# A change to a kernel

A Trainium2 kernel in raw Bass. Each change is traced through the code before it is run; then its result is given, and at the end why.

## The inputs

From the reference program:

~~~python
kernel_name = 'mk_cond_seq_d4_seqx_r4_57fb8c'
~~~

The reference program's inputs, by name, type and shape:

~~~text
x: float32 [2, 1024, 256]
cond_1024: float32 [2, 256]
L0_cond_Wm: float32 [256, 1536]
L0_cond_bm: float32 [1536]
L0_cond_Lam_re: float32 [64]
L0_cond_Lam_im: float32 [64]
L0_cond_B_re: float32 [64, 256]
L0_cond_B_im: float32 [64, 256]
L0_cond_C_re: float32 [256, 64]
L0_cond_C_im: float32 [256, 64]
L0_cond_D_diag: float32 [256]
L0_cond_log_step: float32 [64]
L0_cond_Wc: float32 [256, 512]
L0_cond_bc: float32 [512]
L0_cond_W1: float32 [256, 1024]
L0_cond_b1: float32 [1024]
L0_cond_W2: float32 [1024, 256]
L0_cond_b2: float32 [256]
L1_cond_norm1_w: float32 [256]
L1_cond_film1_w: float32 [256, 512]
L1_cond_film1_b: float32 [512]
L1_cond_q_w: float32 [256, 256]
L1_cond_q_b: float32 [256]
L1_cond_k_w: float32 [256, 256]
L1_cond_k_b: float32 [256]
L1_cond_v_w: float32 [256, 256]
L1_cond_v_b: float32 [256]
L1_cond_proj_w: float32 [256, 256]
L1_cond_proj_b: float32 [256]
L1_cond_norm2_w: float32 [256]
L1_cond_film2_w: float32 [256, 512]
L1_cond_film2_b: float32 [512]
L1_cond_mlp_w1: float32 [256, 1024]
L1_cond_mlp_b1: float32 [1024]
L1_cond_mlp_w2: float32 [1024, 256]
L1_cond_mlp_b2: float32 [256]
L2_cond_ln_g: float32 [256]
L2_cond_ln_b: float32 [256]
L2_cond_W1: float32 [256, 256]
L2_cond_b1: float32 [256]
L2_cond_W2: float32 [256, 8192]
L2_cond_b2: float32 [8192]
L3_cond_ln_g: float32 [256]
L3_cond_ln_b: float32 [256]
L3_cond_Wg: float32 [256, 256]
L3_cond_bg: float32 [256]
L3_cond_Wb: float32 [256, 256]
L3_cond_bb: float32 [256]
L3_cond_Wqkv: float32 [768, 256]
L3_cond_bqkv: float32 [768]
L3_cond_Wp: float32 [256, 256]
L3_cond_bp: float32 [256]
L3_cond_W1: float32 [1024, 256]
L3_cond_b1: float32 [1024]
L3_cond_W2: float32 [256, 1024]
L3_cond_b2: float32 [256]
~~~

## The kernel

This version passes the check below. Parts that the changes do not touch are left out, as marked.

~~~python
from contextlib import ExitStack
import numpy as np
import concourse.bass as bass
from concourse import mybir
F32 = mybir.dt.float32
BF16 = mybir.dt.bfloat16
F32R = mybir.dt.float32r
I32 = mybir.dt.int32
ALU = mybir.AluOpType
ACT = mybir.ActivationFunctionType
AX_X = mybir.AxisListType.X
P = 128
B, T, D = 2, 1024, 256
KB = D // P
NT = T // P
HALF = 512
NC = T // HALF
TPC = HALF // P
TWO = NT // 2
FF = 4 * D
NF = FF // P
S5 = 64
HEADS, HD = 16, 16
GH = 4
NG = HEADS // GH
RANK = 8
LR = 4 * RANK * D
LCH = 1024
# ... lines 29 to 32 left out
TERMS = [(0, 0), (0, 1), (1, 0)]
# ... lines 34 to 37 left out
NPART = 2
KFULL = KSTK + NPART
UNIT = GH * TPC
# ... lines 41 to 50 left out
NTURN = 3
# ... lines 52 to 57 left out
PU, PM, P1, P2, P3 = range(0, 10, 2)
NPAR = 10
VC = dict(norm1=0, norm2=2, ln3_g=4, ln3_b=6, q_b=8, k_b=10, q3_b=12, k3_b=14, D=16, b1=18, mb1=26,
          lam_re=34, lam_im=35, log_step=36)
NVC = 37
BV, BP, MB2, BV3, BP3, B20 = range(6)
GA, GF, S3, B3 = range(4)
NTILE = NC * NF
# ... lines 66 to 82 left out
SCHED = [("nr", 0), ("nn", 0), ("gk", 0), ("ba", 0), ("n0", 0), ("sx", 1), ("bu", 0), ("gg", 0), ("sq", 1), ("cg", 0), ("as", 0), ("bu", 1), ("gr", 0), ("gg", 1),
         ("an", 0), ("nn", 1), ("ya", 0), ("n0", 1), ("ad", 0), ("gc", 0), ("cg", 1), ("y0", 0), ("yn", 0), ("ad", 1), ("bu", 2),
         ("ad", 2), ("ws", 0), ("bu", 3), ("yn", 1), ("gk", 1), ("lr", 0), ("bg", 0), ("ma", 0), ("ya", 1), ("lr", 1),
         ("y0", 1), ("mb", 0)]
FIRST = mlps(0, "m", {0: [None, ("ws", 1), ("yn", 2), ("yn", 3), None, ("lr", 2)], 4: [("lr", 3)], 6: [("gb", 0)],
                      8: [None, None, None, ("lr", 4)], 11: [("lr", 5)], 13: [("lr", 6)], 16: [None, None, None, ("lr", 7)]},
             {NTILE - 1: [("h0", 0)], B * NTILE - 6: [("wt", 0)], B * NTILE - 5: [("wh", 0)], B * NTILE - 4: [("wv", 0)],
              B * NTILE - 3: [("n1", 0)]})
SCHED += FIRST[1:] + [("h0", 1)]
# ... lines 92 to 103 stand in the diff
def turn_step(m):
    return NT * m + (UNIT - LEAD) // 2 + 1
TURN = {turn_step(m): m for m in range(1, NUNIT)}
SOLO = turn_step(NUNIT - 1) + 1
for j in range(QJOBS):
    SCHED += [("qk3", QJOBS + j), ("mx", EARLY)]
    EARLY += 1
    if EARLY >= UNIT + 2 and ("tm", 0) not in SCHED:
        SCHED.append(("tm", 0))
# ... lines 113 to 132 left out
def turned(b, stage):
    return [(b, stage, h, k) for h in range(NC) for k in range(KB)]
# ... lines 135 to 144 left out
def act_jobs(stage, b):
    if stage in ("n0", "m", "n1", "n2", "x2", "n3"):
        return turned(b, stage)
    if stage in ("ma", "mb"):
# ... lines 149 to 151 left out
    if stage in ("gg", "ba", "gr", "gc", "gk", "lr"):
        return [(b, stage)]
    if stage in ("u0", "u1"):
        b, i = divmod(b, NTILE)
        return [(b, "h" + stage[1], i // NF, i % NF)]
    if stage in ("wt", "wv"):
# ... lines 158 to 160 left out
    if stage in ("att", "az", "ao"):
        jobs = []
        for kind, x in attention(stage):
            jobs += {"s": [], "v": [(b, "v1", x)], "t": [(b, "p", x, i) for i in range(2)], "o": [(b, "o", x)]}.get(kind, [])
# ... lines 165 to 167 left out
    if stage == "qk3":
        b, j = divmod(b, QJOBS)
        k, r = divmod(j, 2 * NC)
        side, c = divmod(r, NC)
        return [(b, "qk3", side, c, k)]
# ... lines 173 to 179 stand in the diff
    return []
def split_jobs(stage, b):
    return act_jobs(stage, b) if stage in ("m", "ma", "mb", "n2", "u0", "u1") else []
def dve_jobs(stage, b):
    if stage == "bu":
# ... lines 185 to 188 left out
    if stage in ("hd", "hx"):
        return [(b, stage)]
    if stage in ("d0", "d1"):
# ... lines 192 to 195 left out
def max_jobs(stage, n):
    if stage == "mx":
        return [("max", n)]
    if stage == "step":
        turn = [("turn", TURN[n])] if n in TURN else []
        return turn + [("max", LEAD + 2 * n + i) for i in range(2) if LEAD + 2 * n + i < NMAX]
    return [("turn", n)] if stage == "tm" else []
def number(jobs_of):
    jobs = [j for stage, b in SCHED for j in jobs_of(stage, b)]
    return {j: n for n, j in enumerate(jobs)}
def order(*stages):
    return {x: n for n, x in enumerate(x for x in SCHED if x[0] in stages)}
# ... lines 208 to 214 stand in the diff
def build(nc, I, out):
    AJ, DJ, SJ, MJ = number(act_jobs), number(dve_jobs), number(split_jobs), number(max_jobs)
    AE = evacuations(AJ)
    NORM = order("n0", "y0", "h0", "pr", "f2", "end")
    BY_DVE = {x: n for n, x in enumerate(x for x in NORM if x != ("n0", 1))}
    PRE = order("y0", "h0", "pr", "f2")
    NORMED = order("h0", "pr", "f2")
    halves_done = [("nn", b, h) for tag, b in SCHED if tag == "nn" for h in range(NC)]
# ... lines 223 to 225 left out
    with ctx:
        def sb(name, shape, dt=F32):
            return ctx.enter_context(nc.sbuf_tensor(name, shape, dt))
        def sem(name):
            return ctx.enter_context(nc.semaphore(name))
        with ExitStack() as halves:
            def half(name, n):
                return halves.enter_context(nc.sbuf_tensor(name, [P, n], F32R))
            XSR = half("XSR", B * KB * T)
# ... lines 235 to 237 left out
        with ExitStack() as rounded:
            def at(name, start, shape):
                n = int(np.prod(shape[1:]))
                with ExitStack() as room:
                    if start:
                        room.enter_context(nc.sbuf_tensor(f"BEFORE_{name}", [P, start], F32))
                    return room.enter_context(nc.sbuf_tensor(name, shape, F32R))
            R0, XN0, WA0, C20 = 8192, 33024, 37120, 41216
            STKR = at("STKR", R0, [P, NPLACE * 4096])
            PARTS = [at(f"PARTS{u}", o, [P, 2, 2, HALF]) for u, o in enumerate((XN0, WA0))]
            WAR = at("WAR", WA0, [P, 4, KB, D])
            C2R = at("C2R", C20, [P, T])
            S2R = at("S2R", C20 + T, [P, T])
            NMT = at("NMT", C20, [UNIT, NPART, P])
            ONES = at("ONES", C20 + NPART * P, [P, 32])
            VR = at("VR", R0, [P, 2, NT * D])
# ... lines 254 to 259 stand in the diff
        R = sb("R", [P, 20736])
        X = sb("X", [P, B, NT, D])
        XN = sb("XN", [P, B, NT, D])
        WA = sb("WA", [P, 4, KB, D])
        WQ3 = sb("WQ3", [P, 3, KB, D])
        WP3 = sb("WP3", [P, KB, D])
        C2 = sb("C2", [P, T])
        S2 = sb("S2", [P, T])
# ... lines 268 to 270 left out
        DG = sb("DG", [P, B, KB, P])
        BC = sb("BC", [P, 6, D])
# ... lines 273 to 275 left out
        PAR = sb("PAR", [P, B, NPAR * KB])
        LA = sb("LA", [P, B, 2, KB, RANK])
        LB = sb("LB", [P, B, 2, D])
        ident = sb("ident", [P, P])
# ... lines 280 to 282 left out
        RST = sb("RST", [P, B, NT])
# ... lines 284 to 286 left out
        SM = sb("SM", [P, B, NT])
# ... lines 288 to 341 left out
        XTR = XSR[:, :].rearrange("p (b k t) -> p b k t", b=B, k=KB)
        WQKV = [[a.rearrange("p (k n) -> p k n", k=KB), WAR[:, w]]
                for w, a in enumerate((C2R[:, KB * D:T], S2R[:, KB * D:T], C2R[:, 0:KB * D]))]
        WVT = C2[:, 0:KB * D].rearrange("p (k n) -> p k n", k=KB)
        VBC = S2[:, 0:KB * P].rearrange("p (k m) -> p k m", k=KB)
        X2T = [flat(XN[:, 1]).rearrange("p (k t) -> p k t", k=KB), XT[:, 1]]
        GT = R[:, 14336:16384].rearrange("p (k t) -> p k t", k=KB)
        Y8 = R[:, 13824:13824 + 2 * QTOK].rearrange("p (s t) -> p s t", s=2)
        STK = STKR[:, :].rearrange("p (s w j t) -> p s w j t", s=NPLACE, w=2, j=JJ)
        QS, KS = STK[:, :, 0], STK[:, :, 1]
        PB = R[:, 12288:16384].rearrange("p (s j q) -> p s j q", s=2, j=GH)
# ... lines 353 to 359 stand in the diff
            return PARTS[j % NPARTS // 2][:, j % 2]
        PA = ctx.enter_context(nc.psum_tensor("PA", [P, 4, HALF], F32))
        PD = ctx.enter_context(nc.psum_tensor("PD", [P, 4, HALF], F32))
        PDF = PD[:, :, :].rearrange("p s q -> p (s q)").rearrange("p (s q) -> p s q", s=2)
        DR = nc.dram_tensor("qk_terms", [B, KB, 2, P, len(TERMS), T], F32, kind="Internal").ap()
# ... lines 365 to 379 left out
        s_w3in = sem("last_attention_weights_in")
# ... lines 381 to 415 left out
        s_afull = sem("act_bank_full")
        s_aev = sem("act_bank_evacuated")
        s_aevd = sem("act_bank_evacuated_by_dve")
        s_dfull = sem("dve_bank_full")
# ... lines 420 to 436 left out
        s_qkh = sem("scores_operands_high_ready")
        s_vhi = sem("v_high_ready")
        s_ph = sem("probs_turned_high_ready")
        s_sfull = sem("scores_full")
        s_max1 = sem("scores_max")
# ... lines 442 to 447 stand in the diff
        s_stack = [sem(f"group_stack_in{g}") for g in range(B * NG)]
        s_mfull = sem("maxpass_full")
        s_mred = sem("maxpass_reduced")
        s_nmc = sem("negmax_joined")
        s_nmrow = [sem(f"negmax_rows{m % 4}") for m in range(4)]
# ... lines 453 to 468 left out
        def evacuated(e, *job):
            by_dve, n = AE[AJ[job]]
            e.wait_ge((s_aev, s_aevd)[by_dve], n)
        def slot(gg):
            return (NPLACE - 1, 0, 1)[gg % NSLOT]
        def nmrow_in(e, m):
            e.wait_ge(s_nmrow[m % 4], 16 * NPART * JJ * (m // 4 + 1))
        def qk3_job(j):
            return act_jobs("qk3", j)[0]
        def store_parts(e, j):
            b, _, side, c, k = qk3_job(j)
# ... lines 480 to 482 left out
            e.dma_start(DR[b, k, side, :, both:both + 2, q], parts(j).bitcast(F32)).then_inc(full, 16)
            e.dma_start(DR[b, k, side, :, again, q], parts(j)[:, 0].bitcast(F32)).then_inc(full, 16)
# ... lines 485 to 497 left out
        def _(sp):
# ... lines 499 to 523 left out
            sp.dma_start(BC[:, :, :], I["bc"].partition_broadcast(P)).then_inc(s_bin, 16)
# ... lines 525 to 531 left out
            for n in range(NLCH + 2):
                if n < NLCH:
                    if n >= 2:
                        sp.wait_ge(s_afull, AJ[(n - 2, "lr")] + 1)
# ... lines 536 to 540 left out
                if n >= 2:
# ... lines 542 to 544 left out
                    for b in range(B):
                        src = LRO[b:P:GCOL, i % 2, :]
                        if which < 2:
                            k, p0 = divmod(part // RANK, P)
                            dst = LA[p0:p0 + LCH // RANK, b, which, k, :]
                            src = src.rearrange("a (p r) -> a p r", r=RANK)
                        else:
                            r0 = part // D
                            dst = LB[r0:r0 + LCH // D, b, which - 2, :]
                        sp.dma_start(dst, src).then_inc(s_lrst[i % 2], 16)
# ... lines 555 to 563 left out
            sp.dma_start(WQ3[:, :, :, :], I["wqkv3"]).then_inc(s_w3in, 16)
            sp.dma_start(WP3[:, :, :], kp(I["wp3"])).then_inc(s_w3in, 16)
            sp.wait_ge(s_afull, AJ[(1, "h0", NC - 1, NF - 1)] + 1)
            sp.dma_start(W12[:, 0].rearrange("p (k n) -> p k n", k=KB), kp(I["w1_1"])).then_inc(s_w1in[1], 16)
            sp.wait_ge(s_dfull, DJ[(1, "w20", NT - 1)] + 1)
# ... lines 569 to 627 left out
        def _(po):
# ... lines 629 to 660 left out
            po.sem_inc(s_decay, 1)
# ... lines 662 to 718 left out
            def last_norm_rows(_):
# ... lines 720 to 727 left out
                po.sem_inc(s_last, 1)
# ... lines 729 to 740 left out
            def x2(b):
# ... lines 742 to 745 left out
                po.wait_ge(s_dfull, DJ[(1, "w21", NT - 1)] + 1)
                for a in range(B):
                    po.memset(VP[a][:, :, :, HD:2 * HD], 0.0).then_inc(s_vp, 1)
                    po.wait_ge(s_vp, 2 * a + 1)
                    po.memset(VP[a][:, :, :, HD:HD + 1], float(D) ** 0.5).then_inc(s_vp, 1)
            def qk3(j):
# ... lines 752 to 754 left out
            def heads_out(m):
# ... lines 756 to 759 left out
                po.dma_start(SUMD, uo[HD:P:32, :]).then_inc(s_sumout, 16)
                po.wait_ge(s_sumout, 16 * (m + 1))
                po.dma_start(RS, SUMD.rearrange("j (a x) -> (j a) x", x=UNIT)).then_inc(s_sumin, 16)
                po.wait_ge(s_recip, m + 1)
                po.dma_start(RECD.rearrange("j (a x) -> (j a) x", x=UNIT), RSR).then_inc(s_recout, 16)
# ... lines 765 to 770 left out
                po.tensor_tensor(HN, uo, SUMS, ALU.mult).then_inc(s_hn, 1)
                po.wait_ge(s_hn, m + 1)
                for j in range(GH):
                    k, r = divmod((g * GH + j) * HD, P)
                    po.dma_start(XT[r:r + HD, b, k, c * HALF:(c + 1) * HALF], HN[32 * j:32 * j + HD, :]
                                 ).then_inc(s_hin[b][c], 16)
# ... lines 777 to 782 stand in the diff
                            prebias(b, t, BC[:, BP3, :])
                if kt == 0 and 1 <= m < NUNIT - 1:
                    heads_out(m - 1)
            run({"nn": lambda b: None if b else first_rstd("n0", b), "sx": first_sums, "sq": first_squares, "bg": gated_bias, "as": ada_rstd, "gb": last_norm_rows, "bu": bu, "y0": lambda b: first_rstd("y0", b),
                 "d0": prebias_in_mlp(0, lambda b: BG[:, b, :]), "h0": normed("h0", 1e-6, rms=True), "att": att,
                 "pr": normed("pr", 1e-6, rms=True), "d1": prebias_in_mlp(1, lambda b: BC[:, MB2, :]), "x2": x2,
                 "f2": normed("f2", 1e-5), "qk3": qk3, "step": step, "end": normed("end", 1e-5)})
        @block.scalar
        def _(act):
# ... lines 792 to 798 left out
            act.activation(COLB[:, :, :].rearrange("p n b -> p (n b)"), PD[:, 2, 0:NCB * B], ACT.Copy).then_inc(s_cbe, 1)
            seen = [0]
            def bank(*job):
                n = AJ[job]
                while AE[seen[0]][0]:
                    seen[0] += 1
                assert n == seen[0], (job, n, seen)
                seen[0] += 1
                act.wait_ge(s_afull, n + 1)
                return PA[:, n % 4, :]
            def full_bank(*job):
                n = AJ[job]
                act.wait_ge(s_afull, n + 1)
                return PA[:, n % 4, :]
            def half_normalised(b, h):
                for t in range(h * TPC, (h + 1) * TPC):
                    i = act.activation(XN[:, b, t, :], X[:, b, t, :], ACT.Identity, bias=NB[:, b, t:t + 1],
                                       scale=RST[:, b, t:t + 1])
# ... lines 817 to 821 left out
            def first_rows(_):
                n = GCOL * len(GROUPS[0])
                act.wait_ge(s_rowf, 1)
                act.activation(GR[0][0:n], PD[0:n, 0, :], ACT.Copy).then_inc(s_rowe, 1)
# ... lines 826 to 841 left out
            def gate_rows(tag, u):
                def f(b):
                    act.activation(GB[:, b, u:u + 2, :].rearrange("p s d -> p (s d)"), bank(b, tag), ACT.Copy).then_inc(s_aev, 1)
                return f
            def grouped_rows(b):
                act.activation(GR[1], bank(b, "gr"), ACT.Copy).then_inc(s_aev, 1)
            def state_maps(b):
                act.activation(BA[:, :, :, :].rearrange("p s k n -> p (s k n)"), bank(b, "ba"), ACT.Copy).then_inc(s_aev, 1)
            def lr(n):
                if n >= 2:
                    act.wait_ge(s_lrst[n % 2], 16 * B * (n // 2))
                act.activation(LRO[:, n % 2, :], bank(n, "lr")[:, 0:LG], ACT.Copy).then_inc(s_aev, 1)
# ... lines 854 to 860 left out
            def high_weights(n):
                layer, w = divmod(n, 2)
                if layer == 0:
                    act.wait_ge(s_dfull, DJ[(w, "y0", TWO - 1)] + 1)
                else:
                    act.wait_ge(s_sfull, B * NT)
                act.wait_ge((s_w1in, s_w2in)[w][layer], 16)
                act.activation(WH[layer][w], W12[:, w], ACT.Copy).then_inc(s_whigh, 1)
            def modulated_tile(stage, p, layer):
                def f(b):
                    if stage == "ma":
                        act.wait_ge(s_par, 2)
                    for job in act_jobs(stage, b):
                        q = p * KB + job[3]
                        dst = tile_to_split(layer, job)
                        act.activation(dst, bank(*job), ACT.Identity,
                                       bias=PAR[:, b, q + KB:q + KB + 1], scale=PAR[:, b, q:q + 1]).then_inc(s_aev, 1)
                return f
            def modulated(stage, p):
                def f(b):
                    if stage == "n0" and b == 0:
                        act.wait_ge(s_par, 1)
                    for h in range(NC):
                        for k in range(KB):
                            q = p * KB + k
# ... lines 886 to 891 stand in the diff
                        for k in range(KB):
                            act.activation(dst(b)[:, k, h * HALF:(h + 1) * HALF], bank(b, stage, h, k), func).then_inc(s_aev, 1)
                return f
            def hidden(stage, func, bias, layer):
                def f(part):
                    for b, tag, c, f_ in act_jobs(stage, part):
                        dst = tile_to_split(layer, (b, tag, c, f_))
                        act.activation(dst, bank(b, tag, c, f_), func, bias=vec(bias, f_)).then_inc(s_aev, 1)
                return f
            def qk(b):
                for name, dst in (("q", QT), ("k", KT)):
                    for c in range(NC):
                        for k in range(KB):
                            act.activation(dst[0][:, k, c * HALF:(c + 1) * HALF], full_bank(b, name, c, k), ACT.Identity,
                                           bias=vec(name + "_b", k)).then_inc(s_qkh, 1)
            def probs(b, t):
                act.wait_ge(s_nmax, b * NT + t + 1)
                act.activation(PX[:, t % 2, :], PDF[:, t % 2, :], ACT.Exp, bias=NMS[:, b, t:t + 1],
                               scale=float(D) ** -0.5, accum_out=SM[:, b, t:t + 1]).then_inc(s_exp1, 1)
# ... lines 911 to 922 left out
            def qk3(j):
                b, tag, side, c, k = qk3_job(j)
                if j >= NPARTS:
                    parts_stored(act, j - NPARTS)
                act.activation(parts(j)[:, 0], full_bank(b, tag, side, c, k), ACT.Identity,
                               bias=vec(("q3_b", "k3_b")[side], k)).then_inc(s_hi, 1)
            def rank_rows(tag, s):
                def f(b):
                    act.activation(Y8[:, s, :], bank(b, tag)[:, 0:QTOK], ACT.Copy).then_inc(s_aev, 1)
                return f
            def g(b):
                for j in range(P // GCOL):
                    act.activation(GT[:, :, j * QTOK:(j + 1) * QTOK], bank(b, "g", j).rearrange("p (k t) -> p k t", k=KB),
                                   ACT.Gelu).then_inc(s_aev, 1)
            def copy_heads_out(m):
# ... lines 938 to 940 left out
                act.activation(UOS[m % 2], PA[:, 3, :], ACT.Copy).then_inc(s_uo, 1)
            def step(n):
                m, kt = divmod(n, NT)
                if n == 0:
                    act.wait_ge(s_afull, AJ[(1, "f2", TWO - 1)] + 1)
                if n >= 2:
                    act.wait_ge(s_pv, n - 1)
                for j in range(GH):
                    if j == 3 and kt == 0 and m >= 1:
                        copy_heads_out(m - 1)
                    e = n * GH + j
                    act.wait_ge(s_efull, e + 1)
                    act.activation(PB[:, n % 2, j, :], PA[:, e % NEB, :], ACT.Exp).then_inc(s_exp3, 1)
                if n == NSTEP - 1:
                    copy_heads_out(NUNIT - 1)
# ... lines 956 to 962 stand in the diff
            assert all(by_dve for by_dve, _ in AE[seen[0]:])
        @block.tensor
        def _(pe):
            def row_columns(o, row):
                for k in range(KB):
                    m = pe.transpose(o[:, k * B:(k + 1) * B], row[:, k * P:(k + 1) * P], ident[0:B, 0:B])
# ... lines 969 to 998 left out
            def gates(b):
# ... lines 1000 to 1003 left out
                repeated_row(o[:, D:2 * D], b, "gate_ff", D).then_inc(s_afull, 1)
            def last_rows(b):
                if b == 0:
                    pe.wait_ge(s_ctxb, 1)
                repeated_row(abank(b, "gk"), b, "gamma", HALF).then_inc(s_afull, 1)
            def state_maps(b):
# ... lines 1010 to 1014 left out
                m.then_inc(s_afull, 1)
            def grouped_rows(b):
                pe.wait_ge(s_win[2], 16)
                cond_rows(abank(b, "gr"), 1).then_inc(s_afull, 1)
            def grouped_columns(b):
                evacuated(pe, b, "gr")
                cond_columns(abank(b, "gc"), 1).then_inc(s_afull, 1)
            def hidden_rows(i):
                if i == 0:
                    pe.wait_ge(s_ada, 1)
                    row_columns(abank(0, "ad", 0), TR[1]).then_inc(s_afull, 1)
                elif i == 1:
# ... lines 1027 to 1031 left out
                    m.then_inc(s_afull, 1)
                else:
                    pe.wait_ge(s_gelu, 1)
                    row_columns(abank(0, "ad", 2), TR[3]).then_inc(s_afull, 1)
# ... lines 1036 to 1038 left out
            def bank(kind, jobs, seen, ps, ev, job, rows_):
                n = jobs[job]
                assert n == seen[0], (job, n, seen)
                seen[0] += 1
                if hold[kind]:
                    hold[kind]()
                    hold[kind] = None
                if n >= 4:
                    if kind == "a":
                        evacuated(pe, *AORDER[n - 4])
                    else:
                        pe.wait_ge(ev, n - 3)
                return ps[0:rows_, n % 4, :]
            def abank(*job, rows_=P):
                return bank("a", AJ, sa, PA, None, job, rows_)
            def dbank(*job, rows_=P):
                return bank("d", DJ, sd, PD, s_dev, job, rows_)
            def turn(stage, src, norm=None):
                def f(b):
                    for job in act_jobs(stage, b):
                        h, k = job[2:]
                        if k == 0:
                            if norm == "n0":
                                pe.wait_ge(s_xn0, FIRSTN_HALF[("nn", b, h)])
                            elif norm == "y0":
                                pe.wait_ge(s_xn0, FIRSTN_HALF[("yn", b, h)])
                            elif norm:
                                pe.wait_ge(s_xn, NORMED[(norm, b)] * NC + h + 1)
                            elif stage == "x2":
                                pe.wait_ge(s_dev, DJ[(b, "w21", (h + 1) * TPC - 1)] + 1)
                        o = abank(*job)
                        for t in range(TPC):
                            m = pe.transpose(o[:, t * P:(t + 1) * P], src(b)[:, h * TPC + t, k * P:(k + 1) * P], ident[:, :])
                        m.then_inc(s_afull, 1)
                return f
            def project(o, w, col, b, h, full):
                for k in range(KB):
                    m = pe.matmul(o, w[:, k, col:col + P], XT[:, b, k, h * HALF:(h + 1) * HALF],
                                  start=(k == 0), stop=(k == KB - 1))
                m.then_inc(full, 1)
            def xt_ready(b, stage, h):
                evacuated(pe, b, stage, h, KB - 1)
            def lr(n):
# ... lines 1082 to 1088 left out
                m.then_inc(s_afull, 1)
# ... lines 1090 to 1112 left out
            def up(stage, layer, src):
                parts = [a.rearrange("p (k n) -> p k n", k=KB) for a in (WH[layer][0], WL[0])]
                def f(part):
                    pe.wait_ge(s_wh, 2 * layer + 1)
                    for b, tag, c, f_ in act_jobs(stage, part):
                        pe.wait_ge(s_split, SJ[(b, src, c, KB - 1)] + 1)
                        o = abank(b, tag, c, f_)
                        terms = [(k, w, x) for k in range(KB) for w, x in TERMS]
# ... lines 1121 to 1125 left out
            def mlp_down(tag, hidden, layer):
                parts = [a.rearrange("p (f d) -> p f d", f=NF) for a in (WH[layer][1], WL[1])]
                def f(part):
# ... lines 1129 to 1139 left out
                    for t in range(TPC):
# ... lines 1141 to 1143 left out
                        if last:
                            m.then_inc(s_dfull, 1)
# ... lines 1146 to 1151 left out
            def wt(b):
# ... lines 1153 to 1157 left out
                m.then_inc(s_afull, 1)
# ... lines 1159 to 1161 left out
                m.then_inc(s_afull, 1)
            def wv(b):
# ... lines 1164 to 1169 left out
                m.then_inc(s_afull, 1)
# ... lines 1171 to 1173 left out
                m.then_inc(s_afull, 1)
            def qk(b):
                pe.wait_ge(s_whalf, 2)
                terms = [(k, w, x) for k in range(KB) for w, x in TERMS]
                for name, weights in zip("qk", WQKV):
                    for c in range(NC):
                        pe.wait_ge(s_half1, (b * NC + c + 1) * KB)
                        for k in range(KB):
# ... lines 1182 to 1186 left out
                            m.then_inc(s_afull, 1)
            def scores(b, t):
# ... lines 1189 to 1192 left out
                terms = [(k, q, x) for k in range(KB) for q, x in TERMS]
# ... lines 1194 to 1197 left out
                m.then_inc(s_sfull, 1)
            def values(b, j):
# ... lines 1200 to 1202 left out
                terms = [(k, w, x) for k in range(KB) for w, x in TERMS]
# ... lines 1204 to 1208 left out
                m.then_inc(s_afull, 1)
            def probs_turn(b, t):
                pe.wait_ge(s_exp1, b * NT + t + 1)
                for s in range(2):
# ... lines 1213 to 1216 left out
                    m.then_inc(s_afull, 1)
            def times_v1(b, t):
# ... lines 1219 to 1221 left out
                terms = [(kt, x, v) for kt in range(NT) for x, v in TERMS]
# ... lines 1223 to 1225 left out
                m.then_inc(s_afull, 1)
# ... lines 1227 to 1236 left out
            def down(tag, src, s, ready):
                def f(b):
# ... lines 1239 to 1246 left out
                    m.then_inc(s_afull, 1)
# ... lines 1248 to 1252 left out
            def g(b):
# ... lines 1254 to 1256 left out
                for k in range(KB):
                    for j, o in enumerate(banks):
# ... lines 1259 to 1261 left out
                        if k == KB - 1:
                            m.then_inc(s_afull, 1)
            def f2(b):
                evacuated(pe, b, "a2")
                banks = [abank(b, "f2", j) for j in range(TWO)]
                for u in range(2):
                    for j, o in enumerate(banks):
                        rows = slice(GCOL * j, GCOL * j + RANK)
                        m = pe.matmul(o[:, u * D:(u + 1) * D], Y8[rows, 1, u * P:(u + 1) * P], LB[rows, b, 1, :],
                                      start=True, stop=True)
                        if u == 1:
                            m.then_inc(s_afull, 1)
            def qk3(j):
# ... lines 1275 to 1290 stand in the diff
                if n >= 2:
                    pe.wait_ge(s_mred, n - 1)
                return n % 2 * 2
            def maxpass(n):
                m, r = divmod(n, UNIT)
                gg, c = divmod(m, NC)
                jj, r = divmod(r, UNIT // JJ)
# ... lines 1298 to 1318 left out
            def turn_max(m):
                pe.wait_ge(s_nmc, m + 1)
                o = pair_bank("turn", m)
                pe.transpose(PD[0:UNIT, o, 0:P], NMC[:, :], ident[:, :]).then_inc(s_mfull, 1)
# ... lines 1323 to 1376 left out
            def heads_turned(m):
# ... lines 1378 to 1381 left out
                i.then_inc(s_dfull, 1)
            def heads_back(m):
# ... lines 1384 to 1387 left out
                i.then_inc(s_dfull, 1)
# ... lines 1389 to 1396 left out
            def p3_first(part):
                b, j = divmod(part, TWO)
                c = j // (TWO // NC)
                if b:
                    heads_out_stored(pe, (B * NG - 2) * NC + c)
                    pe.wait_ge(s_dev, DJ[(NUNIT - NC + c, "hx")] + 1)
# ... lines 1403 to 1406 left out
            def p3(part):
                b, j = divmod(part, TWO)
                p3_half(held[-1], b, j, 1).then_inc(s_dfull, 1)
            run({"n0": turn("n0", lambda b: XN[:, b], "n0"), "ad": hidden_rows, "lr": lr, "bu": bu, "ya": y0("ya"), "y0": y0("y0"),
                 "gg": gates, "gk": last_rows, "nn": lambda b: None if b else first_columns(b), "ba": state_maps, "gr": grouped_rows, "gc": grouped_columns,
                 "ma": turn("ma", lambda b: XN[:, b], "y0"), "mb": turn("mb", lambda b: XN[:, b], "y0"),
                 "m": turn("m", lambda b: XN[:, b], "y0"), "u0": up("u0", 0, "m"), "d0": mlp_down("w20", "h0", 0),
                 "n1": turn("n1", lambda b: XN[:, b], "h0"), "wt": wt, "wv": wv, "qk": qk, "att": att("att"), "az": att("az"), "ao": att("ao"),
# ... lines 1415 to 1421 stand in the diff
        def _(ve):
            cnt = [0]
            def link(i):
                cnt[0] += 1
                i.then_inc(s_dstep, 1)
# ... lines 1427 to 1481 left out
            def normalise(stage, b, mean):
                for h in range(NC):
                    ve.wait_ge(s_rstd, NORM[(stage, b)] * NC + h + 1)
                    for t in range(h * TPC, (h + 1) * TPC):
                        if mean:
                            i = ve.tensor_scalar(XN[:, b, t, :], X[:, b, t, :], MV[:, b, t, 0:1], RST[:, b, t:t + 1],
                                                 ALU.subtract, ALU.mult)
                        else:
                            i = ve.tensor_scalar(XN[:, b, t, :], X[:, b, t, :], RST[:, b, t:t + 1], None, ALU.mult)
                    i.then_inc(s_xn, 1)
# ... lines 1492 to 1528 left out
            ve.scalar_tensor_tensor(BX[:, 3, :], BX[:, 1, :], tm(UU), BX[:, 3, :], ALU.mult, ALU.subtract).then_inc(s_bx, 1)
# ... lines 1530 to 1540 left out
            ve.sem_inc(s_cole, 1)
# ... lines 1542 to 1545 left out
            def grouped_columns(b):
                cond_columns(bank_of(b, "gc"), 1).then_inc(s_aevd, 1)
# ... lines 1548 to 1572 left out
                    i = ve.scalar_tensor_tensor(DG[:, b, k, :], ident[:, :], VEC[:, VC["D"] + k:VC["D"] + k + 1],
                                                GB[:, b, GA, k * P:(k + 1) * P], ALU.mult, ALU.mult)
# ... lines 1575 to 1586 left out
                    ve.tensor_copy(ADC[:, :, :].rearrange("p k b -> p (k b)"), bank_of(0, "ad", 0)[:, 0:KB * B]).then_inc(s_aevd, 1)
                elif i == 1:
                    ve.tensor_tensor(TR[2], bank_of(0, "ad", 1)[0:B, 0:D], LNR[2], ALU.add).then_inc(s_aevd, 1)
# ... lines 1590 to 1593 left out
                    ve.tensor_copy(HIDC[:, :, 0:B], bank_of(0, "ad", 2)[:, 0:KB * B].rearrange("p (k b) -> p k b", b=B)
                                   ).then_inc(s_aevd, 1)
            sd = [0]
            def bank(*job, rows_=P):
                n = DJ[job]
                assert n == sd[0], (job, n, sd)
                sd[0] += 1
                ve.wait_ge(s_dfull, n + 1)
                return PD[0:rows_, n % 4, :]
# ... lines 1603 to 1621 left out
            def bu(part):
# ... lines 1623 to 1634 left out
                ve.tensor_tensor(ZC[:, q], Z[:, q], C2[:, q], ALU.mult).then_inc(s_zc, 1)
# ... lines 1636 to 1642 left out
            def low_weights(n):
                layer, w = divmod(n, 2)
                ve.wait_ge(s_whigh, n + 1)
                ve.tensor_tensor(WL[w], W12[:, w], WH[layer][w], ALU.subtract).then_inc(s_wh, 1)
            def split(stage):
                def f(part):
                    for job in split_jobs(stage, part):
# ... lines 1650 to 1655 left out
                        if tag in ("h0", "h1") and chunk:
                            if k < NF - 1:
                                ve.wait_ge(s_used, (chunk - 1) * (NF - 1) + k + 1)
                            else:
                                lb_, c_ = divmod(chunk - 1, NC)
                                l_, b_ = divmod(lb_, B)
                                ve.wait_ge(s_dfull, DJ[(b_, f"w2{l_}", (c_ + 1) * TPC - 1)] + 1)
                        link(ve.tensor_copy(hi, src))
                        ve.tensor_tensor(lo, src, hi, ALU.subtract).then_inc(s_split, 1)
                return f
            def d0(part):
                for b, _, t in dve_jobs("d0", part):
# ... lines 1668 to 1670 left out
                    ve.tensor_tensor(y, bank(b, "w20", t)[:, 0:D], GB[:, b, GF, :], ALU.mult).then_inc(s_dev, 1)
# ... lines 1672 to 1675 left out
            def d1(part):
                for b, _, t in dve_jobs("d1", part):
                    ve.wait_ge(s_pre, PRE[("pr", b)] * NC + t // TPC + 1)
                    x = X[:, b, t, :]
                    ve.tensor_tensor(x, bank(b, "w21", t)[:, 0:D], x, ALU.add).then_inc(s_dev, 1)
# ... lines 1681 to 1689 left out
            def bank_of(*job):
                n = AJ[job]
                ve.wait_ge(s_afull, n + 1)
                return PA[:, n % 4, :]
            def wt(b):
                ve.tensor_copy(WVT.rearrange("p k n -> p (k n)"), bank_of(b, "wt", 0)).then_inc(s_aevd, 1)
                ve.wait_ge(s_zs, B * NC)
                ve.tensor_copy(VBC.rearrange("p k m -> p (k m)"), bank_of(b, "wt", 1)[:, 0:KB * P]).then_inc(s_aevd, 1)
            def wv(b):
                high, low = (a.rearrange("p k n -> p (k n)") for a in WQKV[2])
                o = bank_of(b, "wv", 0)
                link(ve.tensor_copy(high, o))
                ve.tensor_tensor(low, o, high.bitcast(F32), ALU.subtract).then_inc(s_aevd, 1)
                row = BC[:, BP, :]
                ve.wait_ge(s_bin, 16)
                ve.tensor_tensor(row, bank_of(b, "wv", 1)[:, 0:D], row, ALU.add).then_inc(s_aevd, 1)
                evacuated(ve, b, "wv", 1)
                ve.sem_inc(s_rowbias, 1)
            def weight_halves(_):
                ve.wait_ge(s_wain, 32)
                for w in range(2):
                    high, low = WQKV[w]
                    link(ve.tensor_copy(high, WA[:, w]))
                    ve.tensor_tensor(low, WA[:, w], high.bitcast(F32), ALU.subtract).then_inc(s_whalf, 1)
            def tile_halves(b):
                for _, tag, h, k in turned(b, "n1"):
                    evacuated(ve, b, tag, h, k)
                    high, low = (XTR[:, x, k, h * HALF:(h + 1) * HALF] for x in (1 - b, b))
                    tile = XT[:, b, k, h * HALF:(h + 1) * HALF]
                    link(ve.tensor_copy(high, tile))
                    ve.tensor_tensor(low, tile, high.bitcast(F32), ALU.subtract).then_inc(s_half1, 1)
            def scores_max(b, t):
                ve.wait_ge(s_sfull, b * NT + t + 1)
                ve.tensor_reduce(NM[:, t:t + 1], PDF[:, t % 2, :], axis=AX_X, op=ALU.max, negate=True).then_inc(s_max1, 1)
                ve.wait_ge(s_max1, b * NT + t + 1)
                ve.tensor_scalar(NMS[:, b, t:t + 1], NM[:, t:t + 1], float(D) ** -0.5, None, ALU.mult).then_inc(s_nmax, 1)
            def qk(b):
                for i, (name, dst) in enumerate((("q", QT), ("k", KT))):
                    for c in range(NC):
                        for k in range(KB):
                            high, low = (a[:, k, c * HALF:(c + 1) * HALF] for a in dst)
                            bias = VC[name + "_b"] + k
                            ve.wait_ge(s_qkh, ((b * 2 + i) * NC + c) * KB + k + 1)
                            ve.scalar_tensor_tensor(low, bank_of(b, name, c, k), VEC[:, bias:bias + 1], high.bitcast(F32),
                                                    ALU.add, ALU.subtract).then_inc(s_aevd, 1)
            def values(b, j):
                o = pair(bank_of(b, "v1", j))
                ve.tensor_copy(V[0][:, two(j), :], o).then_inc(s_vhi, 1)
                ve.wait_ge(s_vhi, b * TWO + j + 1)
                ve.tensor_tensor(V[1][:, two(j), :], o, V[0][:, two(j), :].bitcast(F32), ALU.subtract).then_inc(s_aevd, 1)
            def probs_low(b, t):
                for s in range(2):
                    high, low = (PTR[:, x, t % NTURN, s * HALF:(s + 1) * HALF] for x in range(2))
                    ve.wait_ge(s_ph, (b * NT + t) * 2 + s + 1)
                    ve.tensor_tensor(low, bank_of(b, "p", t, s), high.bitcast(F32), ALU.subtract).then_inc(s_aevd, 1)
            def weighted_values(b, t):
# ... lines 1746 to 1749 left out
                ve.scalar_tensor_tensor(x, bank_of(b, "o", t)[:, 0:D], RSM[:, b, t:t + 1], x, ALU.mult, ALU.add
                                        ).then_inc(s_aevd, 1)
# ... lines 1752 to 1759 left out
            def f2(b):
                for j in range(TWO):
                    n = AJ[(b, "f2", j)]
                    ve.wait_ge(s_afull, n + 1)
                    x = X[:, b, two(j), :]
                    ve.tensor_tensor(x, pair(PA[:, n % 4, :]), x, ALU.add).then_inc(s_aevd, 1)
                stats(b, lambda h: evacuated(ve, b, "f2", 2 * h + 1))
            def qk3(j):
                b, tag, side, c, k = qk3_job(j)
                n = AJ[(b, tag, side, c, k)]
                high, low = parts(j)[:, 0], parts(j)[:, 1]
                bias = VC[("q3_b", "k3_b")[side]] + k
# ... lines 1772 to 1788 stand in the diff
                return n % 2 * 2
            def reduce_max(n):
                m, r = divmod(n, UNIT)
                jj, r = divmod(r, UNIT // JJ)
                t, kc = divmod(r, NC)
                o = pair_bank("max", n)
# ... lines 1795 to 1799 left out
            def turned_max(m):
# ... lines 1801 to 1804 left out
                ve.tensor_tensor(NMT[:, 1, :], o, NMT[:, 0, :], ALU.subtract).then_inc(s_mred, 1)
            def row_reciprocals(m):
# ... lines 1807 to 1809 left out
                ve.reciprocal(RSR, RS).then_inc(s_recip, 1)
# ... lines 1811 to 1816 left out
            def heads_turned(m):
                o = bank(m, "hd")
                link(ve.reciprocal(RC[:, :], o.rearrange("p (n c) -> p n c", c=32)[:, :, HD]))
                if m == NUNIT - 1:
                    ve.wait_ge(s_dfull, DJ[(m - 1, "hx")] + 1)
# ... lines 1822 to 1827 left out
                ve.sem_inc(s_dev, 1)
            def heads_back(m):
                c = m % NC
                rows = slice(P - GH * HD, P)
                ve.tensor_copy(XT[rows, B - 1, KB - 1, c * HALF:(c + 1) * HALF], bank(m, "hx")[rows, :]).then_inc(s_dev, 1)
# ... lines 1833 to 1835 left out
            def last_stats(part):
                b, h = divmod(part, NC)
                ve.wait_ge(s_dev, DJ[(b, "p3", 2 * h + 1)] + 1)
# ... lines 1839 to 1849 left out
            def end_sum(part):
                b, h = divmod(part, NC)
                ve.wait_ge(s_rstd, NORM[("end", b)] * NC + h + 1)
                for t in range(h * TPC, (h + 1) * TPC):
                    i = ve.scalar_tensor_tensor(XN[:, b, t, :], XN[:, b, t, :], RST[:, b, t:t + 1], X[:, b, t, :],
                                                ALU.mult, ALU.add)
                    if part == B * NC - 1 and t == NT - TPC // 2 - 1:
                        i.then_inc(s_fin, 1)
                i.then_inc(s_fin, 1)
            run({"ws": low_weights, "pn": lambda b: normalise("pr", b, False),
                  "cg": gated_maps, "as": ada_stats, "an": ada_normalise, "ad": hidden_rows, "gc": grouped_columns, "bu": bu,
# ... lines 1861 to 1867 stand in the diff
    import concourse.bacc as _bacc
    from concourse.bass_utils import run_bass_kernel_spmd as _run
    g = {k: np.asarray(v) for k, v in inputs.items()}
    def blocks(a):
        return a.reshape(-1, P).T
    def twice(a, b):
# ... lines 1874 to 1916 left out
~~~

## The check

Each version is built for the chip and then run in the instruction-level simulator with its race detector on. The run must end, and the outputs must be finite and agree with the reference within bounds. A version can fail by a data race, a semaphore race, a deadlock, NaN or inf, wrong values, a read of memory that it has not written, or a refusal by the build. The simulator fills memory that was never written with NaN and refuses most reads of bytes that still belong to an earlier tile.

## Change 1, to the kernel above

~~~diff
--- before.py
+++ after.py
@@ -92,12 +92,12 @@
 SCHED += [("qk", 0), ("lb", 0), ("att", 0), ("az", 0), ("n1", 1), ("ao", 0), ("qk", 1), ("pr", 0), ("pn", 0),
           ("att", 1), ("ws", 2), ("az", 1)]
 SECOND = mlps(1, "n2", {0: [None, ("pr", 1), ("pn", 1)]},
-              {NTILE: [("x2", 0)], NTILE + 1: [("a1", 0)], NTILE + 2: [("g", 0)], NTILE + 3: [("a2", 0)], NTILE + 4: [("f2", 0)],
+              {NTILE - 3: [("w3", 0)], NTILE: [("x2", 0)], NTILE + 1: [("a1", 0)], NTILE + 2: [("g", 0)], NTILE + 3: [("a2", 0)], NTILE + 4: [("f2", 0)],
                NTILE + 5: [("fn", 0)], NTILE + 7: [("n3", 0), ("qk3", 0), ("qk3", 1)],
                NTILE + 8: [("qk3", 2), ("qk3", 3)]})
 SCHED += SECOND[:1] + [("ws", 3), ("ao", 1)] + SECOND[1:]
 SCHED = [x for x in SCHED if x]
-SCHED += [("x2", 1), ("qk3", 4), ("a1", 1), ("g", 1), ("qk3", 5), ("mx", 0), ("qk3", 6), ("mx", 1), ("a2", 1), ("mx", 2), ("mx", 3),
+SCHED += [("x2", 1), ("qk3", 4), ("a1", 1), ("bt", 0), ("g", 1), ("qk3", 5), ("mx", 0), ("bm", 0), ("qk3", 6), ("mx", 1), ("a2", 1), ("mx", 2), ("mx", 3),
           ("f2", 1), ("qk3", 7), ("mx", 4), ("v3", 0), ("mx", 5), ("v3", 1), ("fn", 1), ("mx", 6), ("v3", 2), ("mx", 7), ("v3", 3),
           ("mx", 8), ("n3", 1)]
 EARLY = 9
@@ -173,7 +173,7 @@
     if stage == "v3":
         b, j = divmod(b, TWO)
         return [(b, "v3", j)]
-    if stage in ("a1", "a2"):
+    if stage in ("a1", "a2", "bt", "bm"):
         return [(b, stage)]
     if stage == "f2":
         return [(b, "f2", j) for j in range(TWO)]
@@ -208,7 +208,7 @@
 def evacuations(jobs):
     seen, out = [0, 0], []
     for _, tag, *_ in jobs:
-        by_dve = int(tag in ("ad", "gc", "wt", "wv", "q", "k", "v1", "p", "o", "qk3", "v3", "f2"))
+        by_dve = int(tag in ("ad", "gc", "wt", "wv", "q", "k", "v1", "p", "o", "qk3", "f2", "bt", "bm"))
         seen[by_dve] += 1
         out.append((by_dve, seen[by_dve]))
     return out
@@ -254,6 +254,9 @@
             QLR = at("QLR", R0 + 6144, [P, KB * T])
             QKR = at("QKR", R0 + 8192, [P, 2, KB * T])
             KLR = at("KLR", R0 + 12288, [P, KB * T])
+            WQH = at("WQH", C20 + T // 2, [P, 3, KB, D])
+            WQL = at("WQL", WA0 + 4 * KB * D, [P, 3, KB, D])
+            XH0 = at("XH0", C20 + 2 * T, [P, KB, T])
             PTR = at("PTR", R0 + 14336, [P, 2, NTURN, T])
         XT = sb("XT", [P, B, KB, T])
         W12 = sb("W12", [P, 2, KB * FF])
@@ -353,7 +356,10 @@
         VP = [a.rearrange("p (t h c) -> p t h c", t=NT, h=HEADS)
               for a in (R[:, 8192:12288], W12[:, :, :].rearrange("p w n -> p (w n)"))]
         SUMS, HN = S2[:, 0:HALF], S2[:, HALF:2 * HALF]
-        RS, RSR = C2[:, HALF:HALF + UNIT], C2[:, HALF + UNIT:HALF + 2 * UNIT]
+        RS, RSR = (C2[:, NPART * P + 32 + i * UNIT:NPART * P + 32 + (i + 1) * UNIT] for i in range(2))
+        X3 = [[XH0[:, :, :], XTR[:, 0]], [XTR[:, 0], XTR[:, 1]]]
+        W3 = [WQH, WQL]
+        VB3 = DG[:, 0]
         UOS = [UO[:, :], TG[:, :]]
         OG = flat(XN[:, 1])[:, NT * D - HALF:].rearrange("p (t d) -> p t d", t=TPC)
         def parts(j):
@@ -442,6 +448,10 @@
         s_nmax = sem("negmax_ready")
         s_exp1 = sem("probs1_ready")
         s_hi = sem("qk_high_ready")
+        s_w3high = sem("last_attention_weights_high_ready")
+        s_w3half = sem("last_attention_weight_halves_ready")
+        s_half3 = sem("last_layer_tile_halves_ready")
+        s_bp3 = sem("last_bias_row_ready")
         s_ones = sem("ones_ready")
         s_onein = [sem("ones_rows_in_first_slots"), sem("ones_rows_in_last_slot")]
         s_spill = [[sem(f"parts{b}_stored{u}") for u in range(NPARTS)] for b in range(B)]
@@ -777,6 +787,7 @@
             def step(n):
                 m, kt = divmod(n, NT)
                 if n == 0:
+                    po.wait_ge(s_bp3, 1)
                     for b in range(B):
                         po.wait_ge(s_xn, (NORMED[("f2", b)] + 1) * NC)
                         for t in range(NT):
@@ -886,6 +897,24 @@
                             act.activation(XT[:, b, k, h * HALF:(h + 1) * HALF], bank(b, stage, h, k), ACT.Identity,
                                            bias=PAR[:, b, q + KB:q + KB + 1], scale=PAR[:, b, q:q + 1]).then_inc(s_aev, 1)
                 return f
+            def last_weights(_):
+                act.wait_ge(s_w3in, 32)
+                act.wait_ge(s_sfull, B * NT)
+                act.activation(WQH[:, :, :, :], WQ3[:, :, :, :], ACT.Copy).then_inc(s_w3high, 1)
+            def last_tiles(b):
+                for job in turned(b, "n3"):
+                    _, _, h, k = job
+                    o, q = bank(*job), P3 * KB + k
+                    for dst in (X3[b][0], XT[:, b]):
+                        i = act.activation(dst[:, k, h * HALF:(h + 1) * HALF], o, ACT.Identity,
+                                           bias=PAR[:, b, q + KB:q + KB + 1], scale=PAR[:, b, q:q + 1])
+                    i.then_inc(s_aev, 1)
+            def v3(j):
+                b, j = divmod(j, TWO)
+                if b == 0 and j == 0:
+                    act.wait_ge(s_dfull, DJ[(1, "w21", NT - 1)] + 1)
+                act.activation(VP[b][:, 2 * j:2 * j + 2, :, 0:HD],
+                               bank(b, "v3", j).rearrange("p (t h d) -> p t h d", t=2, h=HEADS), ACT.Copy).then_inc(s_aev, 1)
             def copied(stage, dst, func=ACT.Copy):
                 def f(b):
                     for h in range(NC):
@@ -956,7 +985,7 @@
             run({"ws": high_weights, "nr": first_rows, "nn": first_normalise, "sx": first_sums, "yn": second_normalise, "gg": gate_rows("gg", 0),
                  "gk": gate_rows("gk", 2), "gr": grouped_rows, "ba": state_maps, "lr": lr, "ad": hidden_rows, "n0": modulated("n0", PU),
                  "ma": modulated_tile("ma", PM, 0), "mb": modulated_tile("mb", PM, 0), "m": modulated_tile("m", PM, 0), "n1": modulated("n1", P1),
-                 "n2": modulated_tile("n2", P2, 1), "n3": modulated("n3", P3),
+                 "n2": modulated_tile("n2", P2, 1), "n3": last_tiles, "w3": last_weights, "v3": v3,
                  "u0": hidden("u0", ACT.Gelu_apprx_tanh, "b1", 0), "u1": hidden("u1", ACT.Gelu, "mb1", 1),
                  "qk": qk, "att": att("att"), "az": att("az"), "x2": copied("x2", lambda b: X2T[b]), "a1": rank_rows("a1", 0), "a2": rank_rows("a2", 1),
                  "g": g, "qk3": qk3, "step": step})
@@ -1275,16 +1304,34 @@
                 b, tag, side, c, k = qk3_job(j)
                 if j == 0:
                     pe.wait_ge(s_w3in, 32)
-                xt_ready(b, "n3", c)
-                project(abank(b, tag, side, c, k), WQ3[:, side], k * P, b, c, s_afull)
+                    pe.wait_ge(s_w3half, 1)
+                pe.wait_ge(s_half3, (b * NC + c + 1) * KB)
+                o = abank(b, tag, side, c, k)
+                terms = [(i, w, x) for i in range(KB) for w, x in TERMS]
+                for n, (i, w, x) in enumerate(terms):
+                    m = pe.matmul(o, W3[w][:, side, i, k * P:(k + 1) * P], X3[b][x][:, i, c * HALF:(c + 1) * HALF],
+                                  start=(n == 0), stop=(n == len(terms) - 1))
+                m.then_inc(s_afull, 1)
             def v3(j):
                 b, j = divmod(j, TWO)
                 o = abank(b, "v3", j)
+                terms = [(k, w, x) for k in range(KB) for w, x in TERMS]
                 for u in range(2):
                     t = 2 * j + u
-                    for k in range(KB):
-                        m = pe.matmul(o[:, u * D:(u + 1) * D], XT[:, b, k, t * P:(t + 1) * P], WQ3[:, 2, k, :],
-                                      start=(k == 0), stop=(k == KB - 1))
+                    for n, (k, w, x) in enumerate(terms):
+                        m = pe.matmul(o[:, u * D:(u + 1) * D], X3[b][x][:, k, t * P:(t + 1) * P], W3[w][:, 2, k, :],
+                                      start=(n == 0), stop=(n == len(terms) - 1))
+                m.then_inc(s_afull, 1)
+            def bias_turned(b):
+                o = abank(b, "bt")
+                for k in range(KB):
+                    m = pe.transpose(o[:, k * P:(k + 1) * P], BC[:, BV3, k * P:(k + 1) * P], ident[:, :])
+                m.then_inc(s_afull, 1)
+            def bias_projected(b):
+                evacuated(pe, b, "bt")
+                o = abank(b, "bm")
+                for k in range(KB):
+                    m = pe.matmul(o[:, 0:D], VB3[:, k, :], WP3[:, k, :], start=(k == 0), stop=(k == KB - 1))
                 m.then_inc(s_afull, 1)
             def pair_bank(*job):
                 n = MJ[job]
@@ -1415,7 +1462,7 @@
                  "n2": turn("n2", lambda b: XN[:, b], "pr"), "u1": up("u1", 1, "n2"), "d1": mlp_down("w21", "h1", 1),
                  "x2": turn("x2", lambda b: X[:, b]), "a1": down("a1", lambda b: X2T[b], 0, turned_ready), "g": g,
                  "a2": down("a2", lambda b: GT, 1, gelu_ready), "f2": f2,
-                 "n3": turn("n3", lambda b: XN[:, b], "f2"), "qk3": qk3, "v3": v3, "mx": maxpass, "tm": turn_max,
+                 "n3": turn("n3", lambda b: XN[:, b], "f2"), "qk3": qk3, "v3": v3, "bt": bias_turned, "bm": bias_projected, "mx": maxpass, "tm": turn_max,
                  "step": step, "hd": heads_turned, "hx": heads_back, "p3k": p3_ahead, "p3a": p3_first, "p3": p3})
             assert sa[0] == len(AJ) and sd[0] == len(DJ)
         @block.vector
@@ -1772,17 +1819,22 @@
                 ve.wait_ge(s_hi, j + 1)
                 ve.scalar_tensor_tensor(low, PA[:, n % 4, :], VEC[:, bias:bias + 1], high.bitcast(F32), ALU.add,
                                         ALU.subtract).then_inc(s_aevd, 1)
-            def v3(j):
-                b, j = divmod(j, TWO)
-                n = AJ[(b, "v3", j)]
-                if b == 0 and j == 0:
-                    ve.wait_ge(s_dfull, DJ[(1, "w21", NT - 1)] + 1)
-                ve.wait_ge(s_afull, n + 1)
-                for u in range(2):
-                    i = ve.tensor_tensor(VP[b][:, 2 * j + u, :, 0:HD],
-                                         PA[:, n % 4, u * D:(u + 1) * D].rearrange("p (h d) -> p h d", h=HEADS),
-                                         BC[:, BV3, :].rearrange("p (h d) -> p h d", h=HEADS), ALU.add)
-                i.then_inc(s_aevd, 1)
+            def last_weights(_):
+                ve.wait_ge(s_w3high, 1)
+                ve.tensor_tensor(WQL[:, :, :, :], WQ3[:, :, :, :], WQH[:, :, :, :].bitcast(F32), ALU.subtract).then_inc(s_w3half, 1)
+            def last_halves(b):
+                for job in turned(b, "n3"):
+                    _, _, h, k = job
+                    high, low = (a[:, k, h * HALF:(h + 1) * HALF] for a in X3[b])
+                    evacuated(ve, *job)
+                    ve.tensor_tensor(low, low.bitcast(F32), high.bitcast(F32), ALU.subtract).then_inc(s_half3, 1)
+            def bias_turned(b):
+                ve.tensor_copy(VB3.rearrange("p k m -> p (k m)"), bank_of(b, "bt")[:, 0:KB * P]).then_inc(s_aevd, 1)
+            def bias_projected(b):
+                row = BC[:, BP3, :]
+                ve.scalar_tensor_tensor(row, bank_of(b, "bm")[:, 0:D], float(D) ** -0.5, row, ALU.mult, ALU.add).then_inc(s_aevd, 1)
+                evacuated(ve, b, "bm")
+                ve.sem_inc(s_bp3, 1)
             def pair_bank(*job):
                 n = MJ[job]
                 ve.wait_ge(s_mfull, n + 1)
@@ -1861,7 +1913,7 @@
                  "ya": y0("ya"), "y0": y0("y0"), "ma": split("ma"), "mb": split("mb"), "m": split("m"), "n2": split("n2"), "u0": split("u0"),
                  "u1": split("u1"), "d0": d0, "h0": h0, "lb": lb, "wt": wt, "wh": weight_halves, "wv": wv, "n1": tile_halves, "qk": qk, "att": att("att"), "az": att("az"),
                  "ao": att("ao"), "pr": pr, "d1": d1,
-                 "f2": f2, "fn": lambda b: normalise("f2", b, True), "qk3": qk3, "v3": v3, "mx": reduce_max,
+                 "f2": f2, "fn": lambda b: normalise("f2", b, True), "qk3": qk3, "n3": last_halves, "w3": last_weights, "bt": bias_turned, "bm": bias_projected, "mx": reduce_max,
                  "tm": turned_max, "step": step, "hd": heads_turned, "hx": heads_back, "p3": p3, "st": last_stats, "ea": end_scaled, "eb": end_sum})
             assert sd[0] == len(DJ)
 def kernel(**inputs):
~~~

### Trace

1. Hunks in order.
- SCHED gains ("w3",0), ("bt",0), ("bm",0).
- `act_jobs` gains bt and bm, so `AJ` numbers and PA banks `n % 4` shift.
- `evacuations`: v3 moves to ACT (s_aev); bt and bm go to DVE (s_aevd).
- New F32R aliases WQH, WQL, XH0.
- RS and RSR move inside C2; X3, W3 and VB3 are named.
- Four semaphores: s_w3high, s_w3half, s_half3, s_bp3.
- Pool `step` waits s_bp3.
- ACT gains last_weights, last_tiles, v3.
- PE qk3 and v3 use three-term products; bias_turned and bias_projected are new.
- DVE loses v3 and gains four functions; the dispatch tables follow.

2. Addresses, in words per partition. XSR and XT start at 0 if nothing precedes them; XT has 4096, W12 4096, so R is at 8192, which agrees with R0. R 20736 puts X at 28928 and XN at 33024 (XN0). WA is at 37120 (WA0), WQ3 at 39168, WP3 at 40704, C2 at 41216 (C20), S2 at 42240, with the next tensor at 43264.
WQL is at 37120 + 2048 = 39168, exactly WQ3, 1536 words each. WQH is 41728 to 43264: the upper half of C2 and all of S2. XH0 is 43264 to 45312: the tensors of left-out lines 268 to 270, and possibly beyond. Nothing printed shows their sizes or lifetimes. All aliases lie far below 208 KiB (45312 × 4 = 181248 bytes), and no allocation grows.

3. Does WQH overwrite live data? The old tenants include `WQKV[0][0]` (C2R 512:1024), VBC (S2 0:256) and `WQKV[1][0]` (S2R 512:1024). Their last PE reader is `qk(1)`. ACT `act.wait_ge(s_sfull, B * NT)` needs all 16 score groups, the last eight of which PE issues after qk(1); the Trainium skill states that matmuls complete in program order. `WQKV[2][0]` is C2R 0:512, below WQH. DVE's reads of those halves precede the semaphores PE waited on. Closed by the s_sfull wait. The wait is reachable: att 1 and az 1 precede the w3 position (key `NTILE - 3`, 13, in SECOND).
Later tenants SUMS and HN (S2) are written by heads_out, after unit 0's values product has been copied out. That follows qk3 and v3 on PE, provided all v3 jobs are scheduled before the steps; those lines are left out, but the steps occupy PA banks `e % NEB` and 3, leaving v3 no place among them.

4. RS formerly sat at C2 512, inside WQH. It is now 288 to 304, and RSR 304 to 320. NMT takes 0 to 256 and ONES 256 to 288. No overlap with either or with WQH at 512.

5. WQL in place. ACT waits `s_w3in` 32 (two DMAs of 16) and writes WQH; DVE waits `s_w3high` 1 and computes WQ3 − WQH onto the same elements; PE waits `s_w3half` 1 before the first qk3. No later printed code reads WQ3. The equal start and element order make it a plain in-place operation, legal SBUF operands in one quadrant. Closed.

6. Tiles, b = 0. `last_tiles` writes rounded high to XH0 and full fp32 to XT[:,0], incrementing s_aev on the second activation only. Can DVE see the second but not the first? The skill describes the ACT queue as strict FIFO, and the increment rides on the later engine instruction. DVE's `evacuated(ve, *job)` then lets low = XT[:,0] − XH0 land in XTR[:,0], the same bytes. s_half3 rises 1, 2, 3, 4; PE needs 2 for c=0 and 4 for c=1. qk3 1 has c=1, so v3 0 finds both halves ready.

7. Tiles, b = 1. High goes to XTR[:,0], over the low half of batch 0. Is that still read? SCHED places qk3 0 to 7 and v3 0 to 3 before ("n3",1). ACT waits s_afull for each n3 transpose, which PE completes after those matmuls. DVE's write of XT[:,0] is ordered too, through s_half3 to PE to s_afull. XT[:,1] was X2T[1], whose reader a1 1 precedes on PE. s_half3 values 6 and 8 match `(1*2+c+1)*2`. Closed by s_afull.

8. After that, heads_out for batch 0 writes XT[:,0] while batch 1's high half lives there: a hazard the old code lacked? The transfer follows `s_uo` of unit 0, hence its PE products, which come after qk3 8 to 15 (appended ahead of the steps) and after v3 4 to 7 on the bank argument of step 3. Closed with that reservation.

9. ACT bank order. `bank` skips DVE entries and asserts `n == seen[0]`. n3 calls it once per job, v3 once per job, both at their SCHED places; bt and bm are flagged for DVE and skipped. s_aevd counts need DVE to run in AJ order: bt, qk3 5, bm, qk3 6 agree with SCHED. Waits go through AE, so moved counts follow automatically. The PE waits on v3 inside the steps are left out; the shown waits use `evacuated`.

10. v3 on ACT: the removed DVE wait on `DJ[(1, "w21", NT - 1)]` reappears in ACT at b=0, j=0. It protects both R 8192:12288 and W12. The Pool memsets touch columns HD:2·HD, ACT 0:HD: disjoint. The output strides are t 512, h 32, c 1, so t and h merge; legal.

11. Bias algebra. BC[:, BV3] is equal on all partitions, so its transpose gives `VB3[c,k,m] = bv[128k+c]`. The product with WP3 gives bv·Wp on every row. The denominator column holds sqrt(D) = 16, so values reach the projection scaled by 1/16; `float(D) ** -0.5` matches. Probabilities sum to one, so moving bv past attention is exact. WP3 is loaded before bm, as qk3 0 already waited 32. BC reaches PE through DVE's s_bin wait and later s_aevd. VB3 reuses DG, last read in the first layer; PE order ahead of bt covers it, unless XH0 reaches DG. Even the DVE update has only one PSUM input.

12. s_bp3: DVE waits its own s_aevd for bm, then `sem_inc`; Pool waits 1 before prebias. Single producer, single value.

13. Deadlock around g 1: it takes four banks, needing the preceding four jobs, bt among them. DVE reaches bt after qk3 4, whose ACT half comes before a1. bm follows mx 0 on both PE and DVE. No cycle.

14. Terms `(0,0),(0,1),(1,0)` index W3 and X3 alike; start and stop fall on terms 0 and 5 per output region. In v3 the second column group starts after the first closes, so cleared bits do no harm.

15. Every printed access closes. The riskiest new access is batch 1's high half over batch 0's low half in XT[:,0], closed by `bank(*job)` waiting s_afull behind v3 3. The residual doubt is XH0's unseen neighbours. Forecast: it passes.

Verdict before the run: it passes the check (chance of passing: 77 in 100).

### Result

The version read memory that it had not written, or went out of bounds.

~~~text
RuntimeError: Attempt to read data for sbuf tensor XSR (id: 6) accessed memory that's potentially conflicting with
  - XT (line 228, 
~~~

## Trying a fix

The message reports a read through tensor `XSR` of bytes that belong to `XT`; it is cut after `line 228`, so neither address nor instruction is shown. `XTR` is a view of `XSR` and lies over `XT`. `last_tiles` writes the full tile through `XT[:, b]`. After `evacuated`, `last_halves` reads those bytes as `low.bitcast(F32)`, where `low` comes from `X3[b][1]`, which is `XTR[:, b]`. The bitcast changes the dtype but still names `XSR`. Step 6 checked order and address, and missed whose bytes they were. A repair can read the tile through its writer, `XT`, then store the low half through `XTR`, as `tile_halves` already does. Changing the ACT destination to the float32r view `XTR[:, b]` instead would round the full value. `last_weights` already reads `WQ3` and writes `WQL`; `XH0`, `WQH` and batch 1's high half are read through their writers.

~~~diff
--- before.py
+++ after.py
@@ -1828,5 +1828,6 @@
                     high, low = (a[:, k, h * HALF:(h + 1) * HALF] for a in X3[b])
                     evacuated(ve, *job)
-                    ve.tensor_tensor(low, low.bitcast(F32), high.bitcast(F32), ALU.subtract).then_inc(s_half3, 1)
+                    tile = XT[:, b, k, h * HALF:(h + 1) * HALF]
+                    ve.tensor_tensor(low, tile, high.bitcast(F32), ALU.subtract).then_inc(s_half3, 1)
             def bias_turned(b):
                 ve.tensor_copy(VB3.rearrange("p k m -> p (k m)"), bank_of(b, "bt")[:, 0:KB * P]).then_inc(s_aevd, 1)
~~~

The subtraction now reads the ACT result as `XT` and makes the bytes `XSR`'s only on writing, before `s_half3` admits PE. Addresses, element order, waits and counts stay the same, and no space is added. The main risk is a second fault that this early stop hid: `XH0` covers words 43264 to 45312, where the tensors of left-out lines lie, and the reuse of `DG` and the value product before the steps have not yet been exercised. These leave moderate doubt. Chance of passing: 84 in 100.

The patched version passed the check.

The run confirms that the simulator accepts the tile read under the name XT; the patched version was not run on a chip. The patch only quiets the check: the subtraction takes the same bytes at the same point in the order. It adds no wait and takes back no part of the change. The doubts the forecast named, `XH0`'s neighbours, the reuse of `DG` and the value product, did not show as faults in the simulator. No other printed place needs the same mend.

## Why change 1 failed

The rule that decides the case is the check's refusal of a read of bytes that still belong to another tensor, and the first run's message confirms it.

The repair changes the name under which the bytes are read, not the data or the order. On a chip the old operand would read the same fp32 bits, after the same s_aev wait, so this read does no harm there (not run).

Before the change, `tile_halves` was protected by reading `tile` as XT and writing `low` as XTR.

The trace in hindsight. Step 6 went wrong. It replaced the printed operand `low.bitcast(F32)` with XT[:,0] in its own account, checked order and the s_half3 counts, and never asked under which name those bytes were last written. `tile_halves` shows the accepted form among the printed lines.

Step 5's in-place case differs, because there the input is named WQ3 and the output WQL. Step 15's "Every printed access closes" is false because of the read in step 6. Its doubt about XH0's neighbours was not the fault; the patched version keeps XH0 in the same place and passes, which settles it for the simulator only.

To carry over. When a change reads bytes that overlapping tensors share, in place or not, check that each input operand names the tensor that last wrote those bytes; equal addresses and a correct semaphore wait do not satisfy this simulator.
